# A change to a kernel

A Trainium2 kernel in raw Bass. Each change is traced through the code before it is run; then its result is given, and at the end why.

## The inputs

From the reference program:

~~~python
kernel_name = 'mk_gnn_preln_d1_gnn_r64_00b106'
_drawn_inputs = setup_inputs
def setup_inputs(seed: int=0):
    np.random.seed(seed)
    _w = jnp.asarray
    def _rec_inputs():
        import jax
        import jax.numpy as jnp
        _gk = jax.random.key(seed)
        x = -0.0003713 + 1 * jax.random.normal(jax.random.fold_in(_gk, 1), (100000, 128), jnp.float32)
        src = jax.random.randint(jax.random.fold_in(_gk, 2), (25000,), 0, 100000, jnp.int32)
        dst = jnp.minimum((100000 * jax.random.uniform(jax.random.fold_in(_gk, 3), (25000,)) ** 2.0).astype(jnp.int32), 99999)
        _o = jnp.argsort(dst, stable=True)
        src = src[_o]
        dst = dst[_o]
        return (x, src, dst)
    x, src, dst = _rec_inputs()
    def _L0_gnn_setup():
        import jax, jax.numpy as jnp
        import numpy as np
        N = 100000
        E = 15625
        D_IN = 128
        D_OUT = 128
        key = jax.random.key(seed)
        ks = jax.random.split(key, 6)
        ego_embedding = jax.random.normal(ks[0], (N, D_IN), dtype=jnp.float32)
        norm = jax.random.uniform(ks[1], (N, 1), dtype=jnp.float32)
        src = jax.random.randint(ks[2], (E,), 0, N, dtype=jnp.int32)
        dst = jax.random.randint(ks[3], (E,), 0, N, dtype=jnp.int32)
        s = 1.0 / np.sqrt(D_IN)
        W1 = jax.random.uniform(ks[4], (D_IN, D_OUT), dtype=jnp.float32, minval=-s, maxval=s)
        W2 = jax.random.uniform(ks[5], (D_IN, D_OUT), dtype=jnp.float32, minval=-s, maxval=s)
        return {'ego_embedding': ego_embedding, 'norm': norm, 'src': src, 'dst': dst, 'W1': W1, 'W2': W2}
    _L0_gnn_all = _L0_gnn_setup()
    _L0_gnn_in = {k: v for k, v in _L0_gnn_all.items() if k in ('W1', 'W2')}
    del _L0_gnn_all
    return {'x': x, 'src': src, 'dst': dst, 'L0_gnn_W1': _L0_gnn_in['W1'], 'L0_gnn_W2': _L0_gnn_in['W2']}
def setup_inputs(seed=0):
    import zlib
    import numpy as np
    out = dict(_drawn_inputs(seed))
    spreads = {}
    factors = {'L0_gnn_W2': 3.703}
    for name, (base, spread) in spreads.items():
        noise = np.random.default_rng([zlib.crc32(name.encode()), seed]).standard_normal(out[name].shape)
        drawn = base * np.exp(spread * noise) if base else spread * noise
        out[name] = jnp.asarray(drawn.astype(out[name].dtype))
    for name, factor in factors.items():
        out[name] = (out[name] * factor).astype(out[name].dtype)
    return out
~~~

## The kernel

This version passes the check below. Parts that the changes do not touch are left out, as marked.

~~~python
from contextlib import ExitStack
import numpy as np
import concourse.bass as bass
from concourse import mybir
ALU = mybir.AluOpType
ACT = mybir.ActivationFunctionType
AX = mybir.AxisListType
F32 = mybir.dt.float32
F16 = mybir.dt.float16
BF16 = mybir.dt.bfloat16
I32 = mybir.dt.int32
P = 128
D = 128
EPS = 1e-5
NORM_MIN = 1e-12
SLOPE = 0.2
TD = 16
TE = 4
TS = TD + 2 * TE
NQ = TD // 4
BUFS = 4
XBUFS = 6
DBUFS = 6
SBUFS = 3
UN = 12
class Step:
    def __init__(self, blk, r):
        self.blk, self.r = blk, r
    def __call__(self, d=0):
        return self.blk * UN + (self.r + d)
    def buf(self, d=0, n=BUFS):
        return (self.r + d) % n
    def dma(self, d=0, per=1, n=BUFS):
        return (self.blk * (UN // n) + ((self.r + d) // n + 1)) * (16 * per)
def gnn_preln_kernel(nc, x, src, dst, W1, W2, out):
    N = x.shape[0]
    E = src.shape[0]
    CH = P * TD
    STEPS = -(-N // CH)
    G = STEPS * TE
    assert G * P >= E and D == x.shape[1]
    LASTP = (N - (STEPS - 1) * CH) // TD
    assert (STEPS - 1) * CH + LASTP * TD == N
    Q = G // 2
    QW = 2 * P
    QF = E // QW
    QR = E - QF * QW
    assert QF == Q - 1 and 0 < QR < QW
    RW = G
    RL = E - (P - 1) * RW
    assert 0 < RL <= RW and 2 * RW + TE <= 512
    BEYOND = 1 << 17
    assert N < BEYOND
    PAD = float(1 << 20)
    AHEAD = 3
    LOOPS = (STEPS - 1 - AHEAD) // UN
    srcd = nc.dram_tensor("src_rows", [Q, QW], F32).ap()
    nfd = nc.dram_tensor("same_segment", [Q, QW], BF16).ap()
    GP = G * P
    CW = 4 * P
    padded = nc.dram_tensor("padded_edges", [2, GP], I32).ap()
    sdst = nc.dram_tensor("sorted_dst", [GP + 2, 1], I32).ap()
    ssrc = nc.dram_tensor("sorted_src", [GP + 2, 1], I32).ap()
    flagd = nc.dram_tensor("late_flag", [1, 1], I32).ap()
    lated = nc.dram_tensor("edge_rows", [Q * P, 2 * D], F32).ap()
    with ExitStack() as ctx:
        def sb(name, shape, dt=F32):
            return ctx.enter_context(nc.sbuf_tensor(name, shape, dt))
        def sem(name):
            return ctx.enter_context(nc.semaphore(name))
        def sems(name, n=BUFS):
            return [sem(f"{name}{i}") for i in range(n)]
# ... lines 73 to 83 left out
        xin = sb("xin", [P, DBUFS, TD * D])
        ybuf = sb("ybuf", [P, BUFS, TD * D])
        xo = sb("xo", [P, 2, TD * D])
        ct = sb("ct", [P, 2, 4 * D])
        xs = sb("xs", [P, XBUFS, TE, D])
        xd = sb("xd", [P, XBUFS, TE, D])
        srow = sb("srow", [P, BUFS, TE * P])
        ge = sb("ge", [P, 2, 2, TE * P], F16)
# ... lines 92 to 103 left out
        prod = sb("prod", [P, 2, TE * P])
        msg = sb("msg", [P, 2, TE * D])
        ye = sb("ye", [P, BUFS, TE * D])
        oe = sb("oe", [P, BUFS, TE, D])
        bst = sb("bst", [P, SBUFS, TS * 3])
        mean = bst[:, :, 1::3]
        m2 = bst[:, :, 2::3]
        guard = sb("guard", [P, DBUFS, TD + TE])
        sd = sb("sd", [P, 2 * TE])
        rs = sb("rs", [P, 2, 2 * TE])
        scs = sb("scs", [P, 2, 2 * TE])
        bia = sb("bia", [P, 2, 2 * TE])
        ss = sb("ss", [P, BUFS, TD + TE])
        d2 = sb("d2", [P, TD + 3 * TE])
        dd = sb("dd", [P, TD + 3 * TE])
        rd = sb("rd", [P, TD + 3 * TE])
        junk = sb("junk", [P, TD + TE, D], BF16)
        cjk = sb("cjk", [P, TE, RW], BF16)
        idx = sb("idx", [P, STEPS, 3, 2, 2], I32)
        idl = sb("idl", [P, Q, 2], I32)
        nd = sb("nd", [P, Q, 2])
        stage = sb("stage", [P, XBUFS, 2 * TE], I32)
        sstage = sb("sstage", [P, BUFS, TE], I32)
        lstage = sb("lstage", [P, 2, 2], I32)
        nf16 = sb("nf16", [Q, QW], BF16)
        rowi = sb("rowi", [Q, 2], I32)
        lim = sb("lim", [Q, 1])
        endc = sb("endc", [Q, 7])
        flr = sb("flr", [Q, 1])
        fli = sb("fli", [1, 1], I32)
        ucol = sb("ucol", [Q, 1])
        umax = sb("umax", [1, 1])
        ufli = sb("ufli", [1, 1], I32)
        lrow = sb("lrow", [P, 2, 2 * D])
        nat = xo[0:Q, 1, 0:5 * QW].bitcast(I32).rearrange("q (a w) -> q a w", a=5)
        natf = xo[0:Q, 0, :].rearrange("q (a w) -> q a w", a=8)
        df, nf, nl, cloc, fsm, flf, onesq, ioq = (ye[0:Q, k // 2, k % 2 * QW:(k % 2 + 1) * QW] for k in range(8))
        rows = ybuf[0:1, 0, 0:9 * P].rearrange("o (r p) -> o r p", r=9)
        iotai = oe[:, 0, :, :].rearrange("p t f -> p (t f)")[:, 0:QW].bitcast(I32)
        fdp = xo[:, 1, 5 * QW:5 * QW + 2 * RW].bitcast(I32).rearrange("p (a w) -> p a w", a=2)
        fdd = xo[:, 1, 5 * QW + 2 * RW:5 * QW + 3 * RW].bitcast(I32)
        masks = xin[:, 0, :].rearrange("p (k w) -> p k w", k=4)
        crow, crowf, cjunk, cio = (xin[:, 1, k * CW:(k + 1) * CW] for k in range(4))
        cioi = xin[:, 2, 0:CW].bitcast(I32)
        crowi = crow.bitcast(I32)
        place = xin[:, 2, CW:CW + 1].bitcast(I32)
        placek = xin[:, 2, CW + 1:CW + 5]
        tie = xin[:, 2, CW + 5:CW + 9]
        guardi = xin[0:1, 2, CW + 9:CW + 10].bitcast(I32)
        thr, dcf, cacc, rank = (xin[:, 2, 3 * P * 2 + k * G:3 * P * 2 + (k + 1) * G] for k in range(4))
        ecol = xin[:, 3, 0:3 * G].bitcast(I32).rearrange("p (g c) -> p g c", c=3)
        estage = xin[:, 3, 3 * G:3 * G + 6].bitcast(I32).rearrange("p (b c) -> p b c", b=2)
        pt = ctx.enter_context(nc.psum_tensor("pt", [P, 2, 512], F32))
        pu = ctx.enter_context(nc.psum_tensor("pu", [P, 2, 512], F32))
        pe_s = ctx.enter_context(nc.psum_tensor("pe_s", [P, 512], F32))
        pe_d = ctx.enter_context(nc.psum_tensor("pe_d", [P, 512], F32))
        pe_m = ctx.enter_context(nc.psum_tensor("pe_m", [P, 512], F32))
        pe_x = ctx.enter_context(nc.psum_tensor("pe_x", [P, 512], F32))
# ... lines 162 to 213 left out
        out_stored = sems("out_stored")
        late_stored = sems("late_stored")
        scattered = sems("scattered")
        staged = sem("staged")
        sstaged = sem("sstaged")
# ... lines 219 to 224 left out
        sd_ready = sem("sd_ready")
        rs_chain = sem("rs_chain")
        affine_ready = sem("affine_ready")
        relu_done = sem("relu_done")
        et_done = sem("et_done")
        sum_done = sem("sum_done")
        scan_done = sem("scan_done")
        prod_done = sem("prod_done")
        em_done = sem("em_done")
        msg_done = sem("msg_done")
        ye_done = sem("ye_done")
        t_done = sem("t_done")
        t_evac = sem("t_evac")
        m_done = sem("m_done")
        u_evac = sem("u_evac")
        y_done = sem("y_done")
        ss_done = sem("ss_done")
        d2_ready = sem("d2_ready")
        dd_ready = sem("dd_ready")
        rd_ready = sem("rd_ready")
        f_done = sem("f_done")
        late_got = sems("late_got", 2)
        late_put = sem("late_put")
        lstaged = sem("lstaged")
        def steps(eng, do, last):
            for i in range(UN):
                do(Step(0, i), i)
            with eng.Fori(1, LOOPS) as blk:
                for r in range(UN):
                    do(Step(blk, r), None)
            for i in range(LOOPS * UN, last + 1):
                do(Step(LOOPS, i - LOOPS * UN), i)
        def has(i, d):
            return i is None or 0 <= i + d < STEPS
        def whole(n):
            return [(0, n // 16 * 16), (n // 16 * 16, n)] if n % 16 else [(0, n)]
        def chunk(t, s, i, d):
            if i is not None and i + d == STEPS - 1:
                return t[(STEPS - 1) * CH:N, :].rearrange("(p t) f -> p (t f)", t=TD), whole(LASTP)
            return t[bass.ds(s(d) * CH, CH), :].rearrange("(p t) f -> p (t f)", t=TD), whole(P)
        def more(i, d):
            return 16 * (len(whole(LASTP)) - 1) if i is not None and i + d == STEPS - 1 else 0
        block = ctx.enter_context(nc.Block())
        @block.sync
        def _(sp):
            sp.dma_start(w1[:], W1).then_inc(s_w, 16)
            sp.dma_start(w2[:], W2).then_inc(s_w, 16)
            sp.wait_ge(s_filled, 1)
            flat = lambda t, a, b, q: t[a:b].rearrange("(q w) -> q w", q=q)
            for row, shift in ((0, 0), (2, 1), (3, None)):
                rows_of = flat(src, 0, QF * QW, QF) if shift is None else flat(dst, shift, QF * QW + shift, QF)
                for lo, hi in whole(QF):
                    sp.dma_start(nat[lo:hi, row, :], rows_of[lo:hi]).then_inc(s_nat, 16)
            sp.dma_start(nat[1:QF, 1, :], flat(dst, QW - 1, QF * QW - 1, QF - 1)).then_inc(s_nat, 16)
            sp.dma_start(nat[0:1, 1, 1:QW], flat(dst, 0, QW - 1, 1)).then_inc(s_nat, 16)
            sp.dma_start(nat[QF:Q, 0, 0:QR], flat(dst, QF * QW, E, 1)).then_inc(s_nat, 16)
            sp.dma_start(nat[QF:Q, 1, 0:QR + 1], flat(dst, QF * QW - 1, E, 1)).then_inc(s_nat, 16)
            sp.dma_start(nat[QF:Q, 2, 0:QR - 1], flat(dst, QF * QW + 1, E, 1)).then_inc(s_nat, 16)
            sp.dma_start(nat[QF:Q, 3, 0:QR], flat(src, QF * QW, E, 1)).then_inc(s_nat, 16)
            for a, at in ((0, 0), (1, 1)):
                for lo, hi in ((0, 112), (112, P - 1)):
                    sp.dma_start(fdp[at + lo:at + hi, a, :], flat(dst, lo * RW, hi * RW, hi - lo)).then_inc(s_fd, 16)
            sp.dma_start(fdp[P - 1:P, 0, 0:RL], flat(dst, (P - 1) * RW, E, 1)).then_inc(s_fd, 16)
            sp.wait_ge(s_endc, 1)
            sp.dma_start(nfd, nf16[:]).then_inc(s_nfd, 16)
            sp.dma_start(srcd, natf[:, 0, :]).then_inc(s_nfd, 16)
            sp.wait_ge(s_nfd, 32)
            same_flat = nfd.rearrange("q w -> (q w)")
            src_flat = srcd.rearrange("q w -> (q w)")
            def load_srow(s, d):
                sp.dma_start(
                    srow[:, s.buf(d), :],
                    src_flat[bass.ds(s(d) * (TE * P), TE * P)].rearrange("(o w) -> o w", o=1).to_broadcast([P, TE * P]),
                ).then_inc(srow_loaded[s.buf(d)], 16)
            for i in range(3):
                load_srow(Step(0, 0), i)
            sp.wait_ge(s_late, 1)
            sp.dma_start(flagd, fli[:]).then_inc(s_flag, 16)
            def load_x(s, i, d):
                src_rows, parts = chunk(x, s, i, d)
                b = s.buf(d, DBUFS)
                for half, loaded in enumerate((x_loaded, x_loaded2)):
                    f = slice(half * TD * D // 2, (half + 1) * TD * D // 2)
                    for lo, hi in parts:
                        sp.dma_start(xin[lo:hi, b, f], src_rows[lo:hi, f]).then_inc(loaded[b], 16)
            for d in range(2):
                load_x(Step(0, 0), 0, d)
            def do(s, i):
                if has(i, -4):
                    sp.wait_ge(f_done, s(-3))
                if has(i, 2):
                    load_x(s, i, 2)
                if has(i, 0):
                    sp.dma_start(
                        same[:, s.buf(), :],
                        same_flat[bass.ds(s() * (TE * P), TE * P)].rearrange("(o w) -> o w", o=1).to_broadcast([P, TE * P]),
                    ).then_inc(same_loaded[s.buf()], 16)
                if has(i, 3):
                    if has(i, -1):
                        sp.wait_ge(ge_done, s())
                    load_srow(s, 3)
                if has(i, -4):
                    dst_rows, parts = chunk(out, s, i, -4)
                    for lo, hi in parts:
                        sp.dma_start(dst_rows[lo:hi], xo[lo:hi, s.buf(-4, 2), :]).then_inc(out_stored[s.buf(-4)], 16)
                    sp.dma_start(lated[bass.ds(s(-4) * (2 * P), 2 * P), :].rearrange("(h p) w -> p h w", h=2),
                                 oe[:, s.buf(-4), :, :].rearrange("p (h t) f -> p h (t f)", h=2)
                                 ).then_inc(late_stored[s.buf(-4)], 16)
            steps(sp, do, STEPS + 3)
            for b in range(BUFS):
                n = len(range(b, STEPS, BUFS))
                sp.wait_ge(out_stored[b], 16 * n + (more(STEPS - 1, 0) if b == (STEPS - 1) % BUFS else 0))
                sp.wait_ge(late_stored[b], 16 * n)
        @block.gpsimd
        def _(pool):
            pool.memset(ident[:], 0.0).then_inc(s_zero, 1)
            pool.iota(iotai, pattern=[[1, QW]], base=0, channel_multiplier=0)
            pool.iota(rowi[:, 0:1], pattern=[[0, 1]], base=0, channel_multiplier=1).then_inc(s_iota, 1)
            pool.wait_ge(s_zero, 1)
            pool.affine_select(out=ident[:], in_=ident[:], compare_op=ALU.not_equal, fill=1.0, base=0,
                               pattern=[[-1, P]], channel_multiplier=1).then_inc(s_ident, 1)
            pool.wait_ge(s_uflag, 1)
            unsorted = pool.value_load(ufli[:], min_val=0, max_val=1)
            with pool.If(unsorted > 0):
# ... lines 349 to 364 left out
                def load_chunk(c):
                    pool.dma_start(crowi, padded[0, bass.ds(c * CW, CW)].rearrange("(o w) -> o w", o=1)
                                   .to_broadcast([P, CW])).then_inc(u_row, 16)
                load_chunk(0)
                with pool.Fori(1, GP // CW) as c:
# ... lines 370 to 373 left out
                def stage_group(g, b):
                    pool.tensor_copy(estage[:, b, :], ecol[:, bass.ds(g, 1), :].rearrange("p o c -> p (o c)")
                                     ).then_inc(u_staged, 1)
                def put_group(g, b, first=False, last=False):
                    if not first:
                        pool.wait_ge(u_put, g * 32)
                    pool.wait_ge(u_staged, g + 1)
                    if not last:
                        stage_group(g + 1, 1 - b)
                    for c, to in ((1, sdst), (2, ssrc)):
                        pool.indirect_dma_start(
                            out=to, out_offset=bass.IndirectOffsetOnAxis(ap=estage[:, b, 0:1], axis=0),
                            in_=estage[:, b, c:c + 1], in_offset=None, bounds_check=end_limit, oob_is_err=False,
                        ).then_inc(u_put, 16)
# ... lines 388 to 403 left out
            row_limit = pool.to_reg(N - 1)
            def gather(to, rows, index, limit, done):
                pool.indirect_dma_start(out=to, out_offset=None, in_=rows,
                                        in_offset=bass.IndirectOffsetOnAxis(ap=index, axis=0),
                                        bounds_check=limit, oob_is_err=False).then_inc(done, 16)
            def scatter(rows, index, done):
                pool.indirect_dma_start(out=out, out_offset=bass.IndirectOffsetOnAxis(ap=index, axis=0),
                                        in_=rows, in_offset=None,
                                        bounds_check=row_limit, oob_is_err=False).then_inc(done, 16)
            def stage_gather(s, d):
                pool.tensor_copy(stage[:, s.buf(d, XBUFS), :],
                                 idx[:, bass.ds(s(d), 1), 0:2, :, :].rearrange("p o a q h -> p (o a q h)")
                                 ).then_inc(staged, 1)
            def stage_scatter(s, d):
                pool.tensor_copy(sstage[:, s.buf(d), :],
                                 idx[:, bass.ds(s(d), 1), 2:3, :, :].rearrange("p o a q h -> p (o a q h)")
                                 ).then_inc(sstaged, 1)
            def gather_rows(s, i, d):
                b = s.buf(d, XBUFS)
                if has(i, d - XBUFS):
                    pool.wait_ge(relu_done, s(d - XBUFS + 1))
                    pool.wait_ge(f_done, s(d - XBUFS + 1))
                after = d - XBUFS + 1
                if has(i, after):
                    used = s.buf(after, XBUFS)
                    pool.wait_ge(xs_got[used], s.dma(after, TE, XBUFS))
                    pool.wait_ge(xd_got[used], s.dma(after, TE, XBUFS))
                pool.wait_ge(staged, s(d + 1))
                if has(i, d + 1):
                    stage_gather(s, d + 1)
                for k in range(TE):
                    gather(xs[:, b, k, :], x, stage[:, b, k:k + 1], row_limit, xs_got[b])
                for k in range(TE):
                    gather(xd[:, b, k, :], x, stage[:, b, TE + k:TE + k + 1], row_limit, xd_got[b])
            stage_gather(Step(0, 0), 0)
            stage_scatter(Step(0, 0), 0)
            for i in range(AHEAD):
                gather_rows(Step(0, i), i, 0)
            def do(s, i):
                if has(i, AHEAD):
                    gather_rows(s, i, AHEAD)
                if has(i, -3):
                    b = s.buf(-3)
                    pool.wait_ge(f_done, s(-2))
                    pool.wait_ge(out_stored[b], s.dma(-3) + more(i, -3))
                    if has(i, -4):
                        pool.wait_ge(out_stored[s.buf(-4)], s.dma(-4))
                    if has(i, -6):
                        pool.wait_ge(scattered[s.buf(-6)], s.dma(-6, TE))
                    pool.wait_ge(sstaged, s(-2))
                    if has(i, -2):
                        stage_scatter(s, -2)
                    for k in range(TE):
                        scatter(oe[:, b, k, :], sstage[:, b, k:k + 1], scattered[b])
            steps(pool, do, STEPS + 2)
            for b in range(BUFS):
                n = len(range(b, STEPS, BUFS))
                pool.wait_ge(scattered[b], 16 * TE * n)
                pool.wait_ge(out_stored[b], 16 * n + (more(STEPS - 1, 0) if b == (STEPS - 1) % BUFS else 0))
                pool.wait_ge(late_stored[b], 16 * n)
            pool.wait_ge(s_flag, 16)
            late = pool.value_load(flagd, min_val=0, max_val=1)
            with pool.If(late > 0):
                def bring(q, b):
                    pool.tensor_copy(lstage[:, b, :], idl[:, bass.ds(q, 1), :].rearrange("p o h -> p (o h)")
                                     ).then_inc(lstaged, 1)
                    pool.dma_start(lrow[:, b, :], lated[bass.ds(q * P, P), :]).then_inc(late_got[b], 16)
                def put(q, b, times, first=False, last=False):
                    pool.wait_ge(late_got[b], times * 16 + 16)
                    if not first:
                        pool.wait_ge(late_put, q * 32)
                    pool.wait_ge(lstaged, q + 1)
                    if not last:
                        bring(q + 1, 1 - b)
                    for h in range(2):
                        scatter(lrow[:, b, h * D:(h + 1) * D], lstage[:, b, h:h + 1], late_put)
# ... lines 480 to 488 left out
        def _(dve):
            link = [0]
            def chain(ins):
                link[0] += 1
                ins.then_inc(s_ch, 1)
                dve.wait_ge(s_ch, link[0])
# ... lines 495 to 516 left out
            with nc.allow_low_precision(reason="sums of one -1 and three zeros"):
                dve.tensor_reduce(pickq[:], pick[:].rearrange("p (q a) -> p q a", a=4), AX.X, ALU.add).then_inc(s_const, 1)
            dve.wait_ge(s_nat, 16 * (6 + 3 * len(whole(QF))))
            dve.scalar_tensor_tensor(flf, nat[:, 1, :], 0.0, nat[:, 0, :], ALU.add, ALU.is_gt, accum_out=ucol[:]
# ... lines 521 to 549 left out
            with dve.If(unsorted > 0):
                ulink = [0]
                def uchain(ins, after=0):
                    ulink[0] += 1
                    ins.then_inc(u_ch, 1)
                    dve.wait_ge(u_ch, ulink[0] + after)
# ... lines 556 to 569 left out
                with dve.Fori(0, GP // CW) as c:
# ... lines 571 to 579 left out
                    for k in range(4):
                        dve.wait_ge(u_ch, c * each + (before + 1 + G + k))
                        dve.scalar_tensor_tensor(cjunk, crowf, dcf[:, bass.ds(c * 4 + k, 1)], masks[:, k, :],
                                                 ALU.is_equal, ALU.mult, accum_out=tie[:, k:k + 1]).then_inc(u_ch, 1)
                    dve.wait_ge(u_ch, c * each + (before + 1 + G + 4))
                    dve.tensor_tensor(rank, rank, cacc, ALU.add).then_inc(u_ch, 1)
                    dve.wait_ge(u_ch, c * each + (before + 2 + G + 4))
                    dve.tensor_tensor(rank[:, bass.ds(c * 4, 4)], rank[:, bass.ds(c * 4, 4)], tie, ALU.add
                                      ).then_inc(u_ch, 1)
                dve.wait_ge(u_ch, GP // CW * each + before)
                dve.tensor_scalar(ecol[:, :, 0], rank, 1.0, None, ALU.add).then_inc(u_rank, 1)
                dve.wait_ge(u_rank, 1)
                dve.wait_ge(u_back, 96)
# ... lines 593 to 603 left out
            chain(dve.tensor_reduce(rows[0:1, 5, 0:1], pe_s[0:1, 3 * P:3 * P + Q], AX.X, ALU.max))
            dve.tensor_copy(fli[:], rows[0:1, 5, 0:1]).then_inc(s_late, 1)
            chain(dve.tensor_tensor_scan(rows[0:1, 3, 0:Q], rows[0:1, 1, 0:Q], rows[0:1, 0, 0:Q], 0.0,
                                         ALU.mult, ALU.add))
            dve.tensor_tensor(rows[0:1, 4, 1:Q], rows[0:1, 2, 1:Q], rows[0:1, 3, 0:Q - 1], ALU.mult).then_inc(s_carryrow, 1)
            dve.wait_ge(s_carry, 1)
            chain(dve.tensor_copy(flr[:], pe_d[0:Q, 0:1]))
# ... lines 611 to 621 left out
            dve.tensor_tensor_scan(rows[0:1, 8, Q - 1::-1], rows[0:1, 7, Q - 1::-1], rows[0:1, 6, Q - 1::-1], 0.0,
                                   ALU.mult, ALU.add).then_inc(s_totalrow, 1)
            dve.wait_ge(s_totals, 1)
            chain(dve.tensor_copy(flr[:], pe_d[0:Q, 0:1]))
# ... lines 626 to 643 left out
            dve.tensor_scalar(ftab[:, 0, :], fdp[:, 0, :], 32.0, None, ALU.mult)
            dve.tensor_scalar(ftab[:, 1, :], fdp[:, 1, :], 0.25, None, ALU.mult).then_inc(s_ftab, 1)
            ndf = nd[:].rearrange("p q h -> p (q h)")
            s4f = s4[:].rearrange("p q h -> p (q h)")
            def row_masks(s, d, i=None):
                h = s.buf(d, 2)
                dve.wait_ge(srow_loaded[s.buf(d)], s.dma(d))
                if i is None or i + d >= 2:
                    dve.wait_ge(lk_done, s(d - 1) * 2)
                dve.tensor_scalar(ge[:, h, 0, :], srow[:, s.buf(d), :], first[:, 0:1], None, ALU.is_ge)
                dve.tensor_scalar(ge[:, h, 1, :], srow[:, s.buf(d), :], first[:, 0:1], None, ALU.is_equal
                                  ).then_inc(ge_done, 1)
            def count_pair(s, d, half):
                dve.wait_ge(lk_done, s(d) * 2 + (half + 1))
                for k in range(2):
                    last = dve.tensor_scalar(cjk[:, half * 2 + k, :], pe_x[:, k * RW:(k + 1) * RW],
                                             s4f[:, bass.ds(s(d) * TE + (half * 2 + k), 1)], None,
                                             ALU.is_equal, ALU.add, accum_out=cnt[:, half * 2 + k:half * 2 + k + 1])
                last.then_inc(cnt_done, 1)
            def degrees(s, d):
                dve.wait_ge(cnt_done, s(d) * 2 + 2)
                dve.scalar_tensor_tensor(deg[:], cnt[:], 1.0, pe_x[:, 2 * RW:2 * RW + TE], ALU.max, ALU.add
                                         ).then_inc(dg_chain, 1)
                dve.wait_ge(dg_chain, s(d + 1))
                dve.tensor_tensor(d2[:, TD + TE:TD + 2 * TE], deg[:], ndf[:, bass.ds(s(d) * TE, TE)], ALU.mult
                                  ).then_inc(dg_done, 1)
            for d in range(2):
                row_masks(Step(0, 0), d, 0)
            for half in range(2):
                count_pair(Step(0, 0), 0, half)
            degrees(Step(0, 0), 0)
            row_masks(Step(0, 0), 2, 0)
            for half in range(2):
                count_pair(Step(0, 0), 1, half)
            dve.wait_ge(dd_ready, 1)
            dve.reciprocal(rd[:], dd[:]).then_inc(rd_ready, 1)
            degrees(Step(0, 0), 1)
            def row_pair(s, d, at, rows):
                return dve.bn_stats(bst[:, s.buf(d, SBUFS), at * 3:(at + 2) * 3], rows)
            def dense_pair(s, d, t, i=None):
                b = s.buf(d, DBUFS)
                if t == 0:
                    dve.wait_ge(x_loaded[b], s.dma(d, 1, DBUFS) + more(i, d))
                if t == TD // 2:
                    dve.wait_ge(x_loaded2[b], s.dma(d, 1, DBUFS) + more(i, d))
                last = row_pair(s, d, t, xin[:, b, t * D:(t + 2) * D].rearrange("p (r f) -> p f r", r=2))
                if t == TD - 2:
                    last.then_inc(bn_done, 1)
            def edge_pair(s, d, k):
                e, t = s.buf(d, XBUFS), k % 2 * 2
                if k == 0:
                    dve.wait_ge(xs_got[e], s.dma(d, TE, XBUFS))
                if k == 2:
                    dve.wait_ge(xd_got[e], s.dma(d, TE, XBUFS))
                rows = xs if k < 2 else xd
                last = row_pair(s, d, TD + k * 2, rows[:, e, t:t + 2, :].rearrange("p r f -> p f r"))
                if k == 3:
                    last.then_inc(be_done, 1)
            def stats_guard(s, d):
                dve.wait_ge(bn_done, s(d + 1))
                dve.tensor_scalar(guard[:, s.buf(d, DBUFS), 0:TD], m2[:, s.buf(d, SBUFS), 0:TD], NORM_MIN * NORM_MIN / D,
                                  EPS * NORM_MIN * NORM_MIN, ALU.mult, ALU.add)
            def mean_part(s, d, k):
                h = s.buf(d, 2)
                m = mean[:, s.buf(d, SBUFS), 0:TD].rearrange("p (q a) -> p a q", a=4)
                r = rest[:].rearrange("p (q a) -> p a q", a=4)
                wide = parts[:, h, :].rearrange("p (a b) -> p a b", b=3 * TD + 1)
                part = [wide[:, :, j * TD:(j + 1) * TD:4] for j in range(3)]
                dve.wait_ge(bn_done, s(d + 1))
                if k:
                    dve.wait_ge(part_chain, s(d) * 3 + k)
                if k == 0:
                    dve.tensor_copy(part[0], m).then_inc(part_chain, 1)
                elif k == 1:
                    dve.tensor_tensor(r, m, part[0], ALU.subtract).then_inc(part_chain, 1)
                elif k == 2:
                    dve.tensor_copy(part[1], r).then_inc(part_chain, 1)
                else:
                    dve.tensor_tensor(part[2], r, part[1], ALU.subtract).then_inc(parts_done, 1)
            def out_row(s, t):
                b, e = s.buf(-2), s.buf(-2, XBUFS)
                if t < TE:
                    f = slice(t * D, (t + 1) * D)
                    dve.scalar_tensor_tensor(oe[:, b, t, :], ye[:, b, f], rd[:, TD + t:TD + t + 1], xd[:, e, t, :],
                                             ALU.mult, ALU.add)
                else:
                    f = slice((t - TE) * D, (t - TE + 1) * D)
                    last = dve.scalar_tensor_tensor(xo[:, s.buf(-2, 2), f], ybuf[:, b, f], rd[:, t - TE:t - TE + 1],
                                                    xin[:, s.buf(-2, DBUFS), f], ALU.mult, ALU.add)
                    if t == TD + TE - 1:
                        last.then_inc(f_done, 1)
            for k in range(4):
                edge_pair(Step(0, 0), 0, k)
            for d in range(2):
                for t in range(0, TD, 2):
                    dense_pair(Step(0, 0), d, t, 0)
                for k in range(4):
                    mean_part(Step(0, 0), d, k)
                stats_guard(Step(0, 0), d)
            def do(s, i):
                if has(i, -1):
                    b, h, hp = s.buf(-1), s.buf(-1, 2), s.buf(-2, 2)
                    dve.wait_ge(et_done, s())
                    dve.wait_ge(same_loaded[b], s.dma(-1))
                    if has(i, -3):
                        dve.wait_ge(em_done, s(-2))
                    if i == 1:
                        start = 0.0
                    else:
                        dve.wait_ge(scan_done, s(-1))
                        start = agg[:, hp, TE * P - 1:TE * P]
                    dve.tensor_tensor_scan(agg[:, h, :], same[:, b, :], pe_s[:], start, ALU.mult, ALU.add
                                           ).then_inc(scan_done, 1)
                if has(i, 0):
                    e, h = s.buf(0, XBUFS), s.buf(0, 2)
                    dve.wait_ge(sd_ready, s(1))
                    if has(i, -2):
                        dve.wait_ge(relu_done, s(-1))
                    dve.reciprocal(rs[:, h, :], sd[:]).then_inc(rs_chain, 1)
                if has(i, -1):
                    hh = s.buf(-1, 2)
                    dve.wait_ge(scan_done, s())
                    dve.tensor_tensor(hsum[:, hh, :], pe_d[:], agg[:, hh, :], ALU.add).then_inc(sum_done, 1)
                    dve.tensor_tensor(prod[:, hh, :], pe_d[:], agg[:, hh, :], ALU.mult).then_inc(prod_done, 1)
                if has(i, 0):
                    dve.wait_ge(rs_chain, s() * 2 + 1)
                    dve.wait_ge(rd_ready, s(1))
                    dve.tensor_tensor(scs[:, h, :], rs[:, h, :], rd[:, TD + TE:TD + 3 * TE], ALU.mult).then_inc(rs_chain, 1)
                    dve.wait_ge(rs_chain, s() * 2 + 2)
                    dve.scalar_tensor_tensor(bia[:, h, :], mean[:, s.buf(0, SBUFS), TD:TS], -1.0, scs[:, h, :], ALU.mult, ALU.mult
                                             ).then_inc(affine_ready, 1)
                if has(i, 2):
                    dve.wait_ge(mt_done, s(1))
                if has(i, -1):
                    dve.wait_ge(u_evac, s() * NQ)
                for q in range(NQ):
                    if has(i, -1):
                        yb = ybuf[:, s.buf(-1), q * 512:(q + 1) * 512]
                        last = dve.scalar_tensor_tensor(yb, yb, SLOPE, yb, ALU.mult, ALU.max)
                        if q == NQ - 1:
                            last.then_inc(y_done, 1)
                    if has(i, 1):
                        edge_pair(s, 1, q)
                if has(i, 2):
                    count_pair(s, 2, 0)
                if has(i, -2):
                    dve.wait_ge(ss_done, s(-1))
                    dve.tensor_tensor(d2[:, 0:TD + TE], ss[:, s.buf(-2), :], guard[:, s.buf(-2, DBUFS), :], ALU.max
                                      ).then_inc(d2_ready, 1)
                if has(i, 3):
                    row_masks(s, 3)
                dve.wait_ge(dd_ready, s(2))
                dve.reciprocal(rd[:], dd[:]).then_inc(rd_ready, 1)
                if has(i, -2):
                    dve.wait_ge(rd_ready, s(2))
                    if has(i, -6):
                        dve.wait_ge(scattered[s.buf(-2)], s.dma(-6, TE))
                        dve.wait_ge(late_stored[s.buf(-2)], s.dma(-6))
                    if has(i, -4):
                        dve.wait_ge(out_stored[s.buf(-4)], s.dma(-4))
                for k in range(TD // 2):
                    if has(i, -2):
                        for t in range(k * 5 // 2, (k + 1) * 5 // 2):
                            out_row(s, t)
                    if has(i, 2):
                        dense_pair(s, 2, 2 * k, i)
                if has(i, 2):
                    mean_part(s, 2, 0)
                    count_pair(s, 2, 1)
                    mean_part(s, 2, 1)
                    stats_guard(s, 2)
                    mean_part(s, 2, 2)
                    degrees(s, 2)
                    mean_part(s, 2, 3)
                if has(i, -1):
                    mb = msg[:, s.buf(-1, 2), :]
                    dve.wait_ge(msg_done, s())
                    dve.tensor_tensor(ye[:, s.buf(-1), :], pe_m[:], mb, ALU.max).then_inc(ye_done, 1)
            steps(dve, do, STEPS + 1)
        @block.scalar
        def _(act):
            act.wait_ge(dg_done, 1)
            act.activation(dd[:], d2[:], ACT.Sqrt).then_inc(dd_ready, 1)
            def means(s, d, i):
                act.wait_ge(mt_done, s(d + 1))
                if has(i, d - 2):
                    act.wait_ge(t_done, s(d - 1) * NQ)
                act.copy(mt[:, s.buf(d, 2), :], pe_s[0:3 * TD, :]).then_inc(mt_ready, 1)
            means(Step(0, 0), 0, 0)
            def do(s, i):
                def relu_quarter(q):
                    act.wait_ge(t_done, s() * NQ + (q + 1))
                    if q >= 2 or has(i, -1):
                        act.wait_ge(m_done, s() * NQ + (q - 1))
                    act.activation(ct[:, q % 2, :], pt[:, q % 2, :], ACT.Relu).then_inc(t_evac, 1)
                def copy_quarter(q):
                    act.wait_ge(m_done, s() * NQ + (q + 1))
                    act.copy(ybuf[:, s.buf(), q * 512:(q + 1) * 512], pu[:, q % 2, :]).then_inc(u_evac, 1)
                def relu_rows(to, rows, scale, bias):
                    for t in range(TE):
                        last = act.activation(to[:, t, :], rows[:, t, :], ACT.Relu, bias=bias[:, t:t + 1],
                                              scale=scale[:, t:t + 1])
                    return last
                def squares(d, first, last):
                    b = s.buf(d)
                    for t in range(first, last):
                        act.activation(junk[:, t, :], ybuf[:, b, t * D:(t + 1) * D], ACT.Square,
                                       accum_out=ss[:, b, t:t + 1])
                if has(i, 0):
# ... lines 853 to 865 left out
                if has(i, 0):
                    if has(i, -4):
                        act.wait_ge(f_done, s(-3))
                    copy_quarter(0)
                if has(i, -2):
                    b = s.buf(-2)
                    act.wait_ge(ye_done, s(-1))
                    for t in range(TE):
                        last = act.activation(junk[:, TD + t, :], ye[:, b, t * D:(t + 1) * D], ACT.Square,
# ... lines 875 to 880 left out
                if has(i, 1):
                    act.wait_ge(dg_done, s(2))
                act.wait_ge(rd_ready, s(1))
                act.activation(dd[:], d2[:], ACT.Sqrt).then_inc(dd_ready, 1)
                if has(i, 0):
                    e, h = s.buf(0, XBUFS), s.buf(0, 2)
# ... lines 887 to 892 left out
                if has(i, 0):
                    relu_rows(hd[:, h], xd[:, e], scs[:, h, TE:2 * TE], bia[:, h, TE:2 * TE]).then_inc(relu_done, 1)
                if has(i, -1):
                    act.wait_ge(em_done, s())
                    if has(i, -3):
                        act.wait_ge(ye_done, s(-2))
                    act.activation(msg[:, s.buf(-1, 2), :], pe_m[:], ACT.Copy, scale=SLOPE).then_inc(msg_done, 1)
                if has(i, 1):
# ... lines 901 to 914 left out
        def _(pe):
# ... lines 916 to 926 left out
            pe.wait_ge(s_carryrow, 1)
            pe.matmul(pe_d[0:Q, 0:1], rows[0:1, 4, 0:Q], ones[0:1, 0:1], start=True, stop=True).then_inc(s_carry, 1)
            pe.wait_ge(s_firstc, 1)
            for k in range(2):
                last = pe.matmul(pe_s[0:1, k * P:k * P + Q], endc[:, 5 + k:6 + k], ident[0:Q, 0:Q], start=True, stop=True)
            last.then_inc(s_firsts, 1)
            pe.wait_ge(s_totalrow, 1)
            pe.matmul(pe_d[0:Q, 0:1], rows[0:1, 8, 1:Q + 1], ones[0:1, 0:1], start=True, stop=True).then_inc(s_totals, 1)
            pe.wait_ge(s_natf, 1)
            for h in range(2):
# ... lines 937 to 962 left out
            def means(s, d, i):
                pe.wait_ge(parts_done, s(d + 1))
                for a in range(4):
                    last = pe.matmul(pe_s[0:3 * TD, a * P:(a + 1) * P], parts[:, s.buf(d, 2), a * 3 * TD:(a + 1) * 3 * TD],
                                     identb[:], start=True, stop=True)
                last.then_inc(mt_done, 1)
            means(Step(0, 0), 0, 0)
            def do(s, i):
                def turn_quarter(q):
                    if q >= 2 or has(i, -1):
                        pe.wait_ge(t_evac, s() * NQ + (q - 1))
                    pe.wait_ge(mt_ready, s(1))
                    for t in range(4):
                        col = q * 4 + t
                        pe.matmul(pt[:, q % 2, t * D:(t + 1) * D], xin[:, s.buf(0, DBUFS), col * D:(col + 1) * D], ident[:],
                                  is_transpose=True, start=t == 0, stop=False)
                    pe.matmul(pt[:, q % 2, :], pickq[:, q:q + 1].to_broadcast([3 * TD, D]), mt[:, s.buf(0, 2), :],
                              start=False, stop=True).then_inc(t_done, 1)
                def mul_quarter(q):
                    pe.wait_ge(t_evac, s() * NQ + (q + 1))
                    if q >= 2 or has(i, -1):
                        pe.wait_ge(u_evac, s() * NQ + (q - 1))
                    for t in range(4):
                        f = slice(t * D, (t + 1) * D)
                        last = pe.matmul(pu[:, q % 2, f], ct[:, q % 2, f], w1[:], start=True, stop=True)
                    last.then_inc(m_done, 1)
# ... lines 989 to 998 left out
                if has(i, -1):
# ... lines 1000 to 1002 left out
                    if has(i, -2):
                        pe.wait_ge(ye_done, s(-1))
                    for t in range(TE):
                        f = slice(t * D, (t + 1) * D)
# ... lines 1007 to 1034 left out
def kernel(**inputs):
# ... lines 1036 to 1039 left out
    for name in ("x", "src", "dst", "L0_gnn_W1", "L0_gnn_W2"):
        a = np.ascontiguousarray(inputs[name])
        arrays[f"in_{name}"] = a
        args.append(nc.dram_tensor(f"in_{name}", a.shape, mybir.dt.from_np(a.dtype), kind="ExternalInput").ap())
    out = nc.dram_tensor("out", arrays["in_x"].shape, F32, kind="ExternalOutput").ap()
# ... lines 1045 to 1048 left out
~~~

## The check

Each version is built for the chip and then run in the instruction-level simulator with its race detector on. The run must end, and the outputs must be finite and agree with the reference within bounds. A version can fail by a data race, a semaphore race, a deadlock, NaN or inf, wrong values, a read of memory that it has not written, or a refusal by the build. The simulator fills memory that was never written with NaN and refuses most reads of bytes that still belong to an earlier tile.

## Change 1, to the kernel above

~~~diff
--- before.py
+++ after.py
@@ -116,7 +116,7 @@
         ss = sb("ss", [P, BUFS, TD + TE])
         d2 = sb("d2", [P, TD + 3 * TE])
         dd = sb("dd", [P, TD + 3 * TE])
-        rd = sb("rd", [P, TD + 3 * TE])
+        rd = sb("rd", [P, 2, TD + 3 * TE])
         junk = sb("junk", [P, TD + TE, D], BF16)
         cjk = sb("cjk", [P, TE, RW], BF16)
         idx = sb("idx", [P, STEPS, 3, 2, 2], I32)
@@ -243,6 +243,8 @@
         dd_ready = sem("dd_ready")
         rd_ready = sem("rd_ready")
         f_done = sem("f_done")
+        oe_scaled = sem("oe_scaled")
+        oe_done = sem("oe_done")
         late_got = sems("late_got", 2)
         late_put = sem("late_put")
         lstaged = sem("lstaged")
@@ -327,6 +329,7 @@
                     dst_rows, parts = chunk(out, s, i, -4)
                     for lo, hi in parts:
                         sp.dma_start(dst_rows[lo:hi], xo[lo:hi, s.buf(-4, 2), :]).then_inc(out_stored[s.buf(-4)], 16)
+                    sp.wait_ge(oe_done, s(-3))
                     sp.dma_start(lated[bass.ds(s(-4) * (2 * P), 2 * P), :].rearrange("(h p) w -> p h w", h=2),
                                  oe[:, s.buf(-4), :, :].rearrange("p (h t) f -> p h (t f)", h=2)
                                  ).then_inc(late_stored[s.buf(-4)], 16)
@@ -422,7 +425,6 @@
                 b = s.buf(d, XBUFS)
                 if has(i, d - XBUFS):
                     pool.wait_ge(relu_done, s(d - XBUFS + 1))
-                    pool.wait_ge(f_done, s(d - XBUFS + 1))
                 after = d - XBUFS + 1
                 if has(i, after):
                     used = s.buf(after, XBUFS)
@@ -440,17 +442,29 @@
             for i in range(AHEAD):
                 gather_rows(Step(0, i), i, 0)
             def do(s, i):
+                if has(i, -3):
+                    b, e, h = s.buf(-3), s.buf(-3, XBUFS), s.buf(-1, 2)
+                    pool.wait_ge(ye_done, s(-2))
+                    pool.wait_ge(rd_ready, s(1))
+                    if has(i, -7):
+                        pool.wait_ge(scattered[b], s.dma(-7, TE))
+                        pool.wait_ge(late_stored[b], s.dma(-7))
+                    rows = ye[:, b, :].rearrange("p (t f) -> p t f", t=TE)
+                    pool.tensor_tensor(oe[:, b, :, :], rows, rd[:, h, TD:TD + TE].unsqueeze(2).to_broadcast([P, TE, D]),
+                                       ALU.mult).then_inc(oe_scaled, 1)
+                    pool.wait_ge(oe_scaled, s(-2))
+                    pool.tensor_tensor(oe[:, b, :, :], oe[:, b, :, :], xd[:, e, :, :], ALU.add).then_inc(oe_done, 1)
                 if has(i, AHEAD):
                     gather_rows(s, i, AHEAD)
                 if has(i, -3):
                     b = s.buf(-3)
-                    pool.wait_ge(f_done, s(-2))
                     pool.wait_ge(out_stored[b], s.dma(-3) + more(i, -3))
                     if has(i, -4):
                         pool.wait_ge(out_stored[s.buf(-4)], s.dma(-4))
                     if has(i, -6):
                         pool.wait_ge(scattered[s.buf(-6)], s.dma(-6, TE))
                     pool.wait_ge(sstaged, s(-2))
+                    pool.wait_ge(oe_done, s(-2))
                     if has(i, -2):
                         stage_scatter(s, -2)
                     for k in range(TE):
@@ -676,7 +690,7 @@
             for half in range(2):
                 count_pair(Step(0, 0), 1, half)
             dve.wait_ge(dd_ready, 1)
-            dve.reciprocal(rd[:], dd[:]).then_inc(rd_ready, 1)
+            dve.reciprocal(rd[:, 1, :], dd[:]).then_inc(rd_ready, 1)
             degrees(Step(0, 0), 1)
             def row_pair(s, d, at, rows):
                 return dve.bn_stats(bst[:, s.buf(d, SBUFS), at * 3:(at + 2) * 3], rows)
@@ -721,17 +735,12 @@
                 else:
                     dve.tensor_tensor(part[2], r, part[1], ALU.subtract).then_inc(parts_done, 1)
             def out_row(s, t):
-                b, e = s.buf(-2), s.buf(-2, XBUFS)
-                if t < TE:
-                    f = slice(t * D, (t + 1) * D)
-                    dve.scalar_tensor_tensor(oe[:, b, t, :], ye[:, b, f], rd[:, TD + t:TD + t + 1], xd[:, e, t, :],
-                                             ALU.mult, ALU.add)
-                else:
-                    f = slice((t - TE) * D, (t - TE + 1) * D)
-                    last = dve.scalar_tensor_tensor(xo[:, s.buf(-2, 2), f], ybuf[:, b, f], rd[:, t - TE:t - TE + 1],
-                                                    xin[:, s.buf(-2, DBUFS), f], ALU.mult, ALU.add)
-                    if t == TD + TE - 1:
-                        last.then_inc(f_done, 1)
+                b = s.buf(-2)
+                f = slice(t * D, (t + 1) * D)
+                last = dve.scalar_tensor_tensor(xo[:, s.buf(-2, 2), f], ybuf[:, b, f], rd[:, s.buf(0, 2), t:t + 1],
+                                                xin[:, s.buf(-2, DBUFS), f], ALU.mult, ALU.add)
+                if t == TD - 1:
+                    last.then_inc(f_done, 1)
             for k in range(4):
                 edge_pair(Step(0, 0), 0, k)
             for d in range(2):
@@ -768,7 +777,7 @@
                 if has(i, 0):
                     dve.wait_ge(rs_chain, s() * 2 + 1)
                     dve.wait_ge(rd_ready, s(1))
-                    dve.tensor_tensor(scs[:, h, :], rs[:, h, :], rd[:, TD + TE:TD + 3 * TE], ALU.mult).then_inc(rs_chain, 1)
+                    dve.tensor_tensor(scs[:, h, :], rs[:, h, :], rd[:, s.buf(-1, 2), TD + TE:TD + 3 * TE], ALU.mult).then_inc(rs_chain, 1)
                     dve.wait_ge(rs_chain, s() * 2 + 2)
                     dve.scalar_tensor_tensor(bia[:, h, :], mean[:, s.buf(0, SBUFS), TD:TS], -1.0, scs[:, h, :], ALU.mult, ALU.mult
                                              ).then_inc(affine_ready, 1)
@@ -793,17 +802,16 @@
                 if has(i, 3):
                     row_masks(s, 3)
                 dve.wait_ge(dd_ready, s(2))
-                dve.reciprocal(rd[:], dd[:]).then_inc(rd_ready, 1)
+                if has(i, -4):
+                    dve.wait_ge(oe_done, s(-3))
+                dve.reciprocal(rd[:, s.buf(0, 2), :], dd[:]).then_inc(rd_ready, 1)
                 if has(i, -2):
                     dve.wait_ge(rd_ready, s(2))
-                    if has(i, -6):
-                        dve.wait_ge(scattered[s.buf(-2)], s.dma(-6, TE))
-                        dve.wait_ge(late_stored[s.buf(-2)], s.dma(-6))
                     if has(i, -4):
                         dve.wait_ge(out_stored[s.buf(-4)], s.dma(-4))
                 for k in range(TD // 2):
                     if has(i, -2):
-                        for t in range(k * 5 // 2, (k + 1) * 5 // 2):
+                        for t in range(2 * k, 2 * k + 2):
                             out_row(s, t)
                     if has(i, 2):
                         dense_pair(s, 2, 2 * k, i)
@@ -818,6 +826,8 @@
                 if has(i, -1):
                     mb = msg[:, s.buf(-1, 2), :]
                     dve.wait_ge(msg_done, s())
+                    if has(i, -5):
+                        dve.wait_ge(oe_done, s(-4))
                     dve.tensor_tensor(ye[:, s.buf(-1), :], pe_m[:], mb, ALU.max).then_inc(ye_done, 1)
             steps(dve, do, STEPS + 1)
         @block.scalar
~~~

### Trace

1. The hunks, in order.
- `rd` becomes `[P, 2, 28]`, which adds 112 bytes per partition.
- Semaphores `oe_scaled` and `oe_done` are new.
- SP waits `oe_done >= s(-3)` before the `lated` store.
- `gather_rows` loses `f_done >= s(d-5)`.
- Pool `do` gains a multiply (`ye`, `rd` to `oe`) and an add (`oe`, `xd` to `oe`), both ahead of `gather_rows`. Before the scatter, `f_done` gives way to `oe_done`.
- The DVE prologue writes `rd[:, 1]`.
- `out_row` keeps only the dense rows.
- `scs` reads `rd[:, s.buf(-1, 2)]`.
- The DVE reciprocal writes slot `s.buf(0, 2)` behind `oe_done >= s(-3)`, and the waits on `scattered` and `late_stored` leave the DVE.
- Row distribution becomes two per `k`.
- The `ye` write waits `oe_done >= s(-4)`.

2. Do the `rd` slots match their readers? The prologue writes slot 1 and makes `rd_ready` 1. Step i writes slot i%2 and makes it i+2. At step 0 `scs` reads slot 11%2-like parity, (-1)%2 = 1, after `rd_ready >= 1`. At step 5 it reads slot 0, written at step 4, after `rd_ready >= 6`. Dense rows at step 5 read slot 1 after `rd_ready >= 7`. Pool at step 5 handles block 2 from slot 0, and DVE step 4 formed that from `d2` for block 4-2 = 2. Its wait is `rd_ready >= 6`. The values belong to the right block.

3. Can slot i%2 be rewritten too early? At DVE step 6 slot 0 is rewritten. The Pool reader of its old contents is Pool step 5, block 2, whose `oe_done` value is 3. The wait is `s(-3)` = 3. The DVE's own earlier reads, `out_row` at step 4 and `scs` at step 5, are covered by its wait `rs_chain >= s() * 2 + 2` at step 5. This closes on `dve.wait_ge(oe_done, s(-3))`.

4. `ye`: Pool step 5 waits `ye_done >= 3`, which is block 2. DVE step 7 rewrites slot 6%4 = 2, whose last block was 2. It waits `oe_done >= 3`. Both directions are covered.

5. `oe`: Pool step 7 writes block 4 into slot 0, last used by block 0. `scattered[0] >= s.dma(-7, 4)` = 64 and `late_stored[0] >= 16` cover both readers. In the loop at blk 1, r 0, `dma(-7, 4)` is (3 + -2 + 1)*64 = 128 for slot 1, blocks 1 and 5, which is right. The multiply-to-add dependency waits `oe_scaled >= s(-2)`. Scatter and `lated` store both wait `oe_done`. The `iotai` alias in `oe` was used during setup, long before `ye_done` reaches 1.

6. Last trips. N = 100000 gives STEPS = 49 and LOOPS = 3. Pool ends at i = 51, block 48, and needs `rd_ready >= 52`. DVE ends at i = 50 and brings it to 52. SP ends at i = 52 and needs `oe_done >= 49`, which Pool step 51 reaches. Nothing waits past the final count.

7. Is there a cycle? DVE step s needs `oe_done` of block s-4, from the head of Pool step s-1. Before that, Pool step s-2 needs `out_stored` of block s-5, which SP step s-1 issues ahead of its new wait, after `f_done` from DVE step s-3. Pool step s-1 itself needs `rd_ready` s and `ye_done` s-3, from DVE steps s-2 and s-3. SP step s-1 then needs block s-5's `oe_done`, from the head of Pool step s-2. Every edge points backward.

8. Operands and space. Pool touches only SBUF in the two new operations. The scale is fp32 with a zero step on its last dimension. `ye`, `oe` and `xd` are all `[P, 4, 128]` views, and `xd` was already gathered: the previous Pool step waited `xd_got` for block s-3 through `after = -2`. Growth of 112 bytes is small.

9. The semaphore waits on `scattered` and `late_stored` have exact values, because block s-3's increments on that slot cannot be issued before the new `oe` writes. `out_stored` cannot run ahead to block s+1 past Pool's wait, since DVE step s+3 needs `oe_done >= s` from Pool step s+2.

10. Now the reuse of `xd`, where `f_done` was removed. At Pool step 6 the add reads `xd[:, e]` with e = (6-3)%6 = 3. Immediately afterwards `gather_rows(s, i, 3)` writes `xd[:, b]` with b = (6+3)%6 = 3, the same 2 KiB per partition. Block 3 is being read while block 9 is fetched. Which wait stands between?
- `relu_done >= s(-2)` = 4 is ACT's count for block 3. ACT never waits on Pool's add.
- `xs_got` and `xd_got` concern block 4, slot 4, gathered earlier.
- `staged >= s(4)` = 10 was raised by the tensor_copy issued in Pool step 5, ahead of the add.
- `stage_gather(s, 4)` follows, but its increment is not awaited in this step.
- The eight gathers then go out; the last four write `xd` slot 3.
- `pool.wait_ge(oe_done, s(-2))` = 4, the only wait on this add in Pool's step, stands after `gather_rows`.

11. Does Pool's queue order close this? The accesses are a Pool compute read and a write carried out by the DMA engines. The Trainium skill's GPSIMD reference states that completion gates whoever waits on the instruction's semaphore and does not hold back the next Pool instruction, since each core moves on alone. The `oe_scaled` wait covers only the multiply, which does not read `xd`. The four `xs` gathers ahead add time but no order. The old code had DVE as reader and `f_done >= s(-2)` as the guard; the new reader has none before the gather.

12. Could the order come indirectly? The DVE waits on `oe_done` for block 3 at its step 7, but Pool step 6 awaits only `rd_ready >= 7` and `ye_done >= 4`, reached earlier. No path from the add's completion to the gather is printed. Slots repeat this way in each step from 3 to 45. The first case is Pool step 3: block 0 read, block 6 gathered, slot 0. There `has(i, -3)` is true, and `relu_done >= 1` alone is the reuse guard.

13. Weighing. Values, counts, space and progress hold. The unguarded pair on `xd` is the finding, met first at Pool step 3. Values would probably come out right. The remaining doubt is whether the detector counts Pool's program order as covering a read followed by a DMA issued from the same queue. The forecast is a data race on `xd`.

Verdict before the run: it fails with a data race (chance of passing: 42 in 100).

### Result

The version failed with a data race.

~~~text
RaceCondition: Single-core race (core 0)
WRITE(xd) without proper synchronization with prior op READ(xd) which is Pool instruction #67, but this WRITE is only synchronized with Pool instructions through #66. The current op is SDMA packets on SWDGE queue 0 (qPoolDynamic) engines 0,1,2,3,4,5,6,7,8,9,10,11,12,13,14,15 (#52 on engine 0).
Prior Instruction I-957 :  PL TensorTensor wait:S[oe_scaled]>=1 out=[dt.float32@oe_set:[[2048, 128], [1, 512]]] in=[dt.float32@oe_set:[[2048, 128], [1, 512]], dt.float32@xd_set:[[3072, 128], [1, 512]]] op=AluOpType.add  update:S[oe_done]++1
Current Instruction I-967 :  PL DMACopy out=[dt.float32@xd_set:[[3072, 128], [1, 128]]] in=[dt.float32@in_x_set:[[128, 100000], [1, 128]], dt.int32@stage_set+4:[[48, 128], [1, 1]], R[Pool_val_99999_887]] queue=qPoolDynamic mode=Copy oob_is_err=False cce_op=AluOpType.bypass single_packet=False ant_dge_precooked=False  update:S[xd_got0]+=16
~~~

## Trying a fix

Steps 10 to 12 found it: the unsynchronized reader is Pool add #67 (I-957, `oe_scaled` >= 1), the writer the block 6 gather I-967 into `xd` slot 0 (`xd_got0`). Sync reaches only #66. `gather_rows` must await that add's `oe_done` where `f_done` was dropped.

~~~diff
--- before.py
+++ after.py
@@ -426,4 +426,5 @@
                 if has(i, d - XBUFS):
                     pool.wait_ge(relu_done, s(d - XBUFS + 1))
+                    pool.wait_ge(oe_done, s(d - XBUFS + 1))
                 after = d - XBUFS + 1
                 if has(i, after):
~~~

With d = 3 the wait is `oe_done >= s(-2)`, exactly the count of the add issued just ahead in the same Pool step, so all `xd` reads of block s-3 end before block s+3 is fetched. That add needs nothing later, so no cycle arises; the first six gathers skip the wait through `has`. The risk left is a second fault hidden behind the first, such as the final blocks' `xd` reads, ordered through `ye_done` only. Chance of passing: 85 in 100.

The patched version passed the check.

The pass confirms that the missing wait was the detected fault and that no second one shows in this check; the patched version was not run on a chip. The patch cures the fault. It gives up overlap between the add and the `xs` gathers; a wait before the `xd` gathers alone, which was not run, would keep that. "through `ye_done` only" is false: Pool also waits on `rd_ready`, which the DVE raises.

## Why change 1 failed

The deciding rule is the one in the Trainium skill's "GPSIMD Engine Reference": an instruction's completion gates what waits on its semaphore and does not hold back the next Pool instruction. Before the change, `f_done` protected the `xd` slot from the refill, because the DVE did the read. Whether data would actually be lost on a chip was not run.

The trace in hindsight. Step 10 decided it, and step 12 rightly named Pool step 3 as the first case. The result settles step 13's doubt: Pool queue order does not cover a DMA write after a Pool read.

Step 8 is false in part: "the previous Pool step waited `xd_got` for block s-3". `gather_rows` last runs at Pool step 45, where it awaits block 43, so for blocks 44 to 48 (Pool steps 47 to 51) Pool makes no such wait. There the DVE's `xd_got` wait in `edge_pair` orders them, passed on through `ye_done` and `rd_ready`. The patched version leaves this as it was, and it passed.

To carry over. When a compute read of a DMA-refilled buffer moves to another engine and the old reader's wait is dropped, check that the refill is issued only after a wait, direct or through other engines, that follows the new reader's completion, or after an explicit drain where the reader sits on the queue that issues the refill; that queue's order alone is not enough.
